# A change to a kernel

A Trainium2 kernel in raw Bass. Each change is traced through the code before it is run; then its result is given, and at the end why.

## The inputs

From the reference program:

~~~python
kernel_name = 'mk_adaln_d2_jaxref_r4_fc2bb1'
~~~

The reference program's inputs, by name, type and shape:

~~~text
L0_attn_x: float32 [4, 1024, 256]
L0_attn_wq_w: float32 [256, 256]
L0_attn_wq_b: float32 [256]
L0_attn_wk_w: float32 [256, 256]
L0_attn_wk_b: float32 [256]
L0_attn_wv_w: float32 [256, 256]
L0_attn_wv_b: float32 [256]
L0_attn_wo_w: float32 [256, 256]
L0_attn_wo_b: float32 [256]
L0_attn_qn_w: float32 [16]
L0_attn_kn_w: float32 [16]
L0_ffn_gate_v: float32 [8, 256]
L0_ffn_gate_g: float32 [8]
L0_ffn_gate_b: float32 [8]
L0_ffn_w1_v: float32 [8, 1024, 256]
L0_ffn_w1_g: float32 [8, 1024]
L0_ffn_b1: float32 [8, 1024]
L0_ffn_w2_v: float32 [8, 256, 1024]
L0_ffn_w2_g: float32 [8, 256]
L0_ffn_b2: float32 [8, 256]
L0_c: float32 [4, 256]
L0_wmod: float32 [256, 1536]
L1_attn_Wqkv: float32 [256, 768]
L1_attn_bqkv: float32 [768]
L1_attn_Wproj: float32 [256, 256]
L1_attn_bproj: float32 [256]
L1_ffn_ln_g: float32 [256]
L1_ffn_ln_b: float32 [256]
L1_ffn_rW: float32 [256, 8]
L1_ffn_rb: float32 [8]
L1_ffn_W1: float32 [8, 256, 512]
L1_ffn_b1: float32 [8, 512]
L1_ffn_W2: float32 [8, 512, 256]
L1_ffn_b2: float32 [8, 256]
L1_c: float32 [4, 256]
L1_wmod: float32 [256, 1536]
~~~

## The kernel

This version passes the check below. Parts that the changes do not touch are left out, as marked.

~~~python
from contextlib import ExitStack
import numpy as np
import concourse.bass as bass
from concourse import mybir
ACT = mybir.ActivationFunctionType
ALU = mybir.AluOpType
AX = mybir.AxisListType
F32 = mybir.dt.float32
BF16 = mybir.dt.bfloat16
F16 = mybir.dt.float16
U32 = mybir.dt.uint32
I32 = mybir.dt.int32
P = 128
B, L, D = 4, 1024, 256
LAYERS = 2
N_TOK = B * L
TILES = N_TOK // P
TPB = L // P
DC = D // P
HEADS, HD = 16, 16
HG = 4
STEPS = B * HEADS // HG
WINDOW = 64
EXPERTS = 8
ROWS = 256
XT = 2 * N_TOK // ROWS + EXPERTS - 1
META = 8
# ... lines 28 to 33 stand in the diff
GROUP = 64
QK_SCALE = 16.0
AUG = 4096.0
QK = 4
HALF = 512
HT = HALF // P
def constants():
    r = np.arange(P)
    out = {}
    out["c_ident"] = np.eye(P, dtype=np.float32)
    out["c_heads"] = (r[:, None] // HD == r[None, :] // HD).astype(np.float32)
    out["c_swap"] = ((r[:, None] ^ 1) == r[None, :]).astype(np.float32)
    q, k = r[:, None], r[None, :]
    causal = np.where(k <= q, 0.0, NEG).astype(np.float32)
    out["c_causal"] = causal
    prev = np.where(q - (k - P) < WINDOW, 0.0, NEG)
    diag = np.where((k <= q) & (q - k < WINDOW), 0.0, NEG)
    out["c_window"] = np.concatenate([prev, diag], 1).astype(np.float32)
    out["c_iota"] = np.tile(np.arange(64, dtype=np.float32), (P, 1))
    out["c_before"] = (r[:, None] < r[None, :]).astype(np.float32)
    inv = (1.0 / np.float32(10000.0) ** (np.arange(0, HD, 2, dtype=np.float32) / np.float32(HD))).astype(np.float32)
    ang = (np.arange(L, dtype=np.float32)[None, :] * inv[(r % HD) // 2][:, None]).astype(np.float32)
    sign = np.where(r % 2 == 0, -1.0, 1.0).astype(np.float32)[:, None]
    out["c_rope"] = (QK_SCALE * np.stack([np.cos(ang), np.sin(ang) * sign], 1)).astype(np.float32)
    meta = np.zeros((P, TILES, 4), np.float32)
    meta[:, :, 0] = np.arange(TILES)[None, :] * P + r[:, None]
    meta[:, :, 1] = np.arange(TILES)[None, :] // TPB
    out["c_meta"] = meta.reshape(P, TILES * 4)
    null = np.zeros((P, 2, 4), np.float32)
# ... lines 63 to 74 left out
class Program:
# ... lines 76 to 78 left out
    def sb(self, ctx, name, shape, dt=F32):
        return ctx.enter_context(self.nc.sbuf_tensor(name, shape, dt))
    def ps(self, ctx, name, shape, dt=F32):
        return ctx.enter_context(self.nc.psum_tensor(name, shape, dt))
    def sem(self, ctx, name):
        handle = ctx.enter_context(self.nc.semaphore(name))
        ctx.callback(lambda: self.nc.gpsimd.sem_clear(handle))
        return handle
# ... lines 87 to 97 left out
    def resident(self, ctx):
        self.x = self.sb(ctx, "x_res", [P, TILES, D])
        self.ident = self.sb(ctx, "ident", [P, P])
        self.ident_bf = self.sb(ctx, "ident_bf", [P, P], BF16)
        self.ident_h = self.sb(ctx, "ident_h", [P, P], F16)
        self.causal = self.sb(ctx, "causal", [P, P], BF16)
        self.window = self.sb(ctx, "window", [P, 2 * P], BF16)
# ... lines 105 to 116 left out
    def setup(self):
        nc, d = self.nc, self.dram
        with ExitStack() as ctx:
# ... lines 120 to 142 left out
            with nc.Block() as block:
# ... lines 144 to 163 left out
                def _(pool):
                    pool.memset(spare[:, :, :], 0.0).then_inc(spare_set, 1)
                    pool.wait_ge(const_in, 48)
                    pool.tensor_copy(self.ident_bf[:, :], self.ident[:, :]).then_inc(cast, 1)
                    pool.tensor_copy(self.ident_h[:, :], self.ident[:, :]).then_inc(cast, 1)
                    pool.tensor_copy(self.causal[:, :], stage[:, 0:P]).then_inc(cast, 1)
                    pool.tensor_copy(self.window[:, :], stage[:, P:3 * P]).then_inc(cast, 1)
# ... lines 171 to 175 left out
                def _(dve):
                    dve.wait_ge(sig, 1)
                    nc.vector.tensor_tensor(sT[:, :, :, :], cT[:, :, :, :], sgm[:, :, :, :], ALU.mult).then_inc(silu, 1)
                    for l in range(2):
# ... lines 180 to 184 left out
                        nc.vector.tensor_scalar(mod_row[:, l, 3, :], kind[:, 4, :], 1.0, None, ALU.add).then_inc(row_ready, 1)
# ... lines 186 to 188 left out
                        nc.vector.tensor_scalar(s, s, -1.0, None, ALU.add).then_inc(gate_ch, 1)
# ... lines 190 to 193 left out
                    for l in range(2):
                        dve.wait_ge(col_mm, l + 1)
                        cols = pcol[:, l, 0:12 * B].rearrange("p (m b) -> p m b", b=B)
                        nc.vector.tensor_copy(self.mod_col[:, l, :, :], cols).then_inc(mod_ch, 1)
                        dve.wait_ge(mod_ch, 2 * l + 1)
                        ca = self.mod_col[:, l, :, :].rearrange("p (g six) b -> p g six b", six=6)[:, :, 2:4, :]
                        nc.vector.tensor_scalar(ca, ca, 1.0, None, ALU.add).then_inc(mod_ch, 1)
                @block.tensor
                def _(pe):
# ... lines 203 to 209 left out
                    for l in range(2):
                        pe.wait_ge(mod_ready, l + 1)
                        for m in range(12):
                            tr = nc.tensor.transpose(pcol[:, l, m * B:(m + 1) * B], mod[:, l, m * P:(m + 1) * P], self.ident[0:B, 0:B])
                        tr.then_inc(col_mm, 1)
    def project(self, layer):
        nc, d = self.nc, self.dram
        rope = layer == 1
        with ExitStack() as ctx:
# ... lines 219 to 235 left out
            hT = sb("hT", [P, 2, DC, HALF])
            raw = sb("raw", [P, 2, HALF]) if not rope else None
            u = sb("u", [P, 4, HALF])
            side = sb("side", [P, 2, HALF])
            rn = sb("rn", [P, 2, HALF]) if rope else sb("rn", [P, 4, HT * HEADS_CH])
            wide = sb("wide", [P, HALF]) if not rope else None
            un = sb("un", [P, 4, HALF])
            part = sb("part", [P, 4, 2, HALF], F16)
# ... lines 244 to 271 left out
            with nc.Block() as block:
                @block.sync
                def _(sp):
# ... lines 275 to 279 left out
                    with nc.allow_non_contiguous_dma(reason="bias and norm columns"):
# ... lines 281 to 287 left out
                        else:
                            for j, n in enumerate("qkv"):
                                sp.dma_start(w[:, :, j * D:(j + 1) * D], d[f"L0_attn_w{n}_wT"].rearrange("(c p) n -> p c n", p=P)).then_inc(w_in, 16)
                            for j, n in enumerate("qk"):
# ... lines 292 to 300 left out
                    def slot(b, k):
# ... lines 302 to 308 left out
                        if at := unit(b, k, LAST):
                            n, q = UNITS * at[0] + at[1], at[1]
                            sp.wait_ge(lo_ready, n + 1)
                            sp.dma_start(pd[:, q % QK, :, bass.ds((2 * at[0] + q // QK) * HALF, HALF)], part[:, q % 4, :, :]).then_inc(part_out[q % 4], 16)
# ... lines 313 to 318 left out
                def _(pool):
# ... lines 320 to 323 left out
                    def slot(b, k):
# ... lines 325 to 330 left out
                        if rope and (at := unit(b, k, 1)):
# ... lines 332 to 336 left out
                            nc.gpsimd.tensor_tensor(side[:, q % 2, :], u[:, q % 4, :], cs[:, 0, half * HALF:(half + 1) * HALF], ALU.mult).then_inc(side_ready, 1)
                        if at := unit(b, k, LAST):
                            n, q = UNITS * at[0] + at[1], at[1]
                            pool.wait_ge(hi_ready, n + 1)
                            nc.gpsimd.tensor_tensor(part[:, q % 4, 1, :], un[:, q % 4, :], part[:, q % 4, 0, :], ALU.subtract).then_inc(lo_ready, 1)
                    run(pool, slot)
                @block.vector
                def _(dve):
# ... lines 345 to 349 left out
                    def slot(b, k):
# ... lines 351 to 364 left out
                        if at := unit(b, k, 1):
# ... lines 366 to 370 left out
                            nc.vector.tensor_tensor(vt[:, half, t, :, 0:HD], pv[:, q % 2, 0:D].rearrange("p (h e) -> p h e", e=HD),
                                                    bv[:, :].rearrange("p (h e) -> p h e", e=HD), ALU.add).then_inc(v_ready, 1)
# ... lines 373 to 377 left out
                        if norm:
                            n, q = UNITS * norm[0] + norm[1], norm[1]
                            dve.wait_ge(stats_ready, n + 1)
                            dve.sem_inc(stats_seen, 1)
                            nc.vector.bn_aggr(mv[:, q % 4, :], stats[:, q % 2, :]).then_inc(mv_ready, 1)
                        if at := unit(b, k, 2):
# ... lines 384 to 388 left out
                            else:
                                nc.vector.tensor_tensor(rn[:, q % 2, :], pax[:, q % 2, :], cs[:, 1, half * HALF:(half + 1) * HALF], ALU.mult).then_inc(mean_ready, 1)
# ... lines 391 to 398 left out
                        if rope and (at := unit(b, k, 2)):
# ... lines 400 to 404 left out
                            nc.vector.tensor_tensor(un[:, q % 4, :], side[:, q % 2, :], rn[:, q % 2, :], ALU.add).then_inc(un_ready, 1)
# ... lines 406 to 414 left out
                def _(act):
                    act.wait_ge(w_in, constants_in)
                    act.wait_ge(vt_set, 3)
                    def slot(b, k):
                        if not rope and (at := unit(b, k, 4)):
# ... lines 420 to 423 left out
                            nc.scalar.activation(wide[:, :].rearrange("p (g e) -> p g e", e=HD), rn[:, q % 4, :].unsqueeze(2).broadcast_to([P, HT * HEADS_CH, HD]),
# ... lines 425 to 460 left out
                        if at := unit(b, k, HIGH):
# ... lines 462 to 466 left out
                            nc.scalar.activation(part[:, q % 4, 0, :], un[:, q % 4, :], ACT.Copy).then_inc(hi_ready, 1)
                    run(act, slot)
                @block.tensor
                def _(pe):
                    pe.wait_ge(w_in, constants_in)
                    def slot(b, k):
                        if at := unit(b, k, 2 - AHEAD):
# ... lines 474 to 477 left out
                            for c in range(DC):
                                tr = nc.tensor.transpose(ptr[:, q % 2, c * P:(c + 1) * P], xn[:, q % 4, c * P:(c + 1) * P], self.ident[:, :])
                            tr.then_inc(tr_done, 1)
# ... lines 481 to 513 left out
                        if not rope and (at := unit(b, k, 4)):
# ... lines 515 to 518 left out
                            for t in range(HT):
                                mm = nc.tensor.matmul(pax[:, 1, t * P:(t + 1) * P], wide[:, t * P:(t + 1) * P], self.ident[:, :], start=True, stop=True)
                            mm.then_inc(spread_done, 1)
                    run(pe, slot)
    def max_units(self, layer):
        out = []
        for i in range(TPB):
            if layer == 0:
                for h0 in (0, 2):
                    out.append((i, (h0, h0 + 1), max(0, i * P - WINDOW), (i + 1) * P, 0))
                continue
            n = (i + 1) * P
            for heads in ([(0, 1)] if n <= HALF // 2 else [(0,), (1,)]):
                for part in range(1 if n <= HALF else 2):
                    for h0 in (0, 2):
                        out.append((i, tuple(h0 + h for h in heads), part * HALF, min(n, HALF * part + HALF), part))
        return out
    def exp_units(self, layer):
        out = []
        for c in range(2):
            unit = []
            for j in range(TPB):
                lo, hi = j * P, (L if layer else (j + 1) * P + WINDOW)
                lo, hi = max(lo, HALF * c), min(hi, HALF * c + HALF)
                if lo < hi:
                    unit.append((j, lo - HALF * c, hi - HALF * c))
            out.append(unit)
        return out
    def attend(self, layer):
        nc = self.nc
        with ExitStack() as ctx:
            T = f"a{layer}_"
            SETS = 4
            NPB = 4
            sb = lambda n, s, t=F32: self.sb(ctx, T + n, s, t)
            sem = lambda n: self.sem(ctx, T + n)
            Ks = [sb(f"Ks{i}", [GROUP + KAUG, HG // 2, L], F16) for i in range(SETS)]
            Qs = [sb(f"Qs{i}", [GROUP + KAUG, HG // 2, L], F16) for i in range(SETS)]
            V4 = [sb(f"V4{i}", [P, TPB, HG, 2 * HD]) for i in range(SETS)]
            probs = sb("probs", [P, NPB, HG, HALF])
            mx = sb("mx", [P, 2, 2, HG, TPB])
            nmr = sb("nmr", [P, HG * TPB])
            nms = sb("nms", [P, 2, HG * TPB], F16)
# ... lines 562 to 567 stand in the diff
            pacc = self.ps(ctx, T + "pacc", [P, 512])
            aug_in = sem("aug_in")
            kq_in = [sem(f"kq_in{i}") for i in range(SETS)]
            max_in = [sem(f"max_in{i}") for i in range(SETS)]
# ... lines 572 to 577 stand in the diff
            NM = len(maxu)
            halves = self.exp_units(layer)
            expu, of_v = [], []
            for c in range(2):
                for k, (j, q0, q1) in enumerate(halves[c]):
                    per = 2 if q1 - q0 <= HALF // 2 else 1
                    heads = (0, 2) if per == 2 else (0, 2, 1, 3)
                    of_v.append(range(len(expu), len(expu) + len(heads)))
                    expu += [(c, k, j, q0, q1, h, per) for h in heads]
            NE = len(expu)
            NV = len(of_v)
            E0 = len(halves[0])
            assert SETS * NV % NPB == 0
            cuts = []
            for v in range(NV):
                c, k, j, q0, q1, _, _ = expu[of_v[v][0]]
                off, parts = c * HALF + q0 - j * P, []
                if off == 0:
                    parts.append((q0, q0 + P, True))
                if layer == 0:
                    parts.append((q0 + max(0, WINDOW - off), q1, False))
                cuts.append((off, parts))
            cut_v = [v for v in range(NV) if cuts[v][1]]
            NC = len(cut_v)
            twice_v = [v for v in range(NV) if len(cuts[v][1]) == 2]
            LATE = 2
            seq = []
            for v in range(NV):
                seq += [("st", u) for u in of_v[v][::2]]
                seq.append(("pv", v - LATE))
                if v == LATE:
                    seq.append(("oT", 1))
                if v == E0 + LATE:
                    seq.append(("oT", 0))
            NP = NM // 2
            EARLY = round(NP * (0.45 if layer else 0.6))
# ... lines 614 to 620 stand in the diff
            for item in seq:
                plan.append(item)
                if item[0] != "st":
                    continue
                act_sum += act_cost(item[1])
                while m < NP and (dve_sum + dve_cost[m] / 2) * act_all <= act_sum * dve_all:
                    plan.append(("max", order[m]) if m < NP - EARLY else ("early", order[m]))
                    dve_sum += dve_cost[m]
                    m += 1
                    if m == NP - EARLY:
                        plan.append(("nm", 0))
                        nm_at = act_sum
                if nm_at is not None and act_sum > nm_at + TURN * act_all:
                    plan.append(("nmT", 0))
                    nm_at = None
            assert m == NP and ("nmT", 0) in plan
            copy_at = 2 * sum(kind == "st" for kind, _ in plan[:plan.index(("nmT", 0))]) - 1
            ring_s, ring_m = [], []
            for kind, a in plan:
                if kind == "st":
                    ring_s += [("st", a), ("st", a + 1)]
                elif kind == "nmT":
                    ring_s.append(("nmT", 0))
                elif kind in ("max", "early"):
                    ring_m += [(kind, 2 * a), (kind, 2 * a + 1)]
                elif kind == "oT":
                    ring_m.append(("oT", a))
            RS, RM = len(ring_s), len(ring_m)
# ... lines 649 to 656 left out
                g = par * length + at
                n = next(n for n in range(1, 2 * banks) if ring[g - n] == ring[g])
                return (0, at - n) if n <= at else (1, at - n + length)
            def free_s(pe, par, s, unit):
                ago, r = before(par, ring_s.index(unit), RS, NBS)
                if isinstance(s, int) and ring_s[r][0] == "nmT" and s - ago == STEPS - 1:
                    more, r = before((par - ago) % SETS, r, RS, NBS)
                    ago += more
                kind, u = ring_s[r]
                if isinstance(s, int) and s < ago:
                    return
                if kind == "st":
                    pe.wait_ge(exp_done, NE * (s - ago) + u + 1)
                else:
                    pe.wait_ge(nmp_ready, s - ago + 2)
            def free_m(pe, par, s, unit):
                r = ring_m.index(unit) - NBM
                ago = 0 if r >= 0 else 1
                kind, a = ring_m[r]
                if isinstance(s, int) and s == 0 and (ago or (kind, a) == ("oT", 1)):
                    pe.wait_ge(m_done, NM + 2 * EARLY + (r if ago else r - NBM) + 1)
                elif kind == "oT":
                    pe.wait_ge(norm_done, 2 * (s - ago) + 2 - a)
                else:
                    n = NM + 2 * EARLY + NM * (s - ago) + nth_max[r] + 1
                    if isinstance(s, int):
                        n = min(n, NM * STEPS)
                    pe.wait_ge(m_done, n)
# ... lines 685 to 691 stand in the diff
                pd = self.parts_d[layer]
                for dst, base, slots in ((Qs[par], 0, SLOT_Q), (Ks[par], D, SLOT_K)):
                    for r in range(2):
                        row = bass.ds(hg * (HG * HD) + base + r * (2 * HD), 2 * HD)
                        for s, part in enumerate(slots):
                            src = pd[part, row, bass.ds(b * L, L)].rearrange("(g e) n -> e g n", e=HD)
                            sp.dma_start(dst[r * GROUP + s * HD:r * GROUP + (s + 1) * HD, :, :], src).then_inc(kq_in[par], 16)
                vsrc = self.v_d[layer][bass.ds(b * L, L), bass.ds(hg * (HG * 2 * HD), HG * 2 * HD)].rearrange("(t p) n -> p t n", p=P)
                sp.dma_start(V4[par][:, :, :, :].rearrange("p t h e -> p t (h e)"), vsrc).then_inc(kq_in[par], 16)
            def send_max(eng, par, s):
                eng.wait_ge(nmp_ready, s + 1)
                for r in range(2):
                    for p in range(2):
                        row = r * GROUP + KROWS + p
                        eng.dma_start(Qs[par][row:row + 1, :, :].rearrange("a h (i q) -> a (h i) q", q=P), nmp[2 * TPB * r:2 * TPB * (r + 1), p, :]).then_inc(max_in[par], 16)
            def pe_max(pe, at, par, s, pair, body=None):
# ... lines 708 to 714 stand in the diff
                        pe.wait_ge(m_done, NM * s + u - NBM + 1)
                    for k, h in enumerate(hs):
                        mm = nc.tensor.matmul(pmx[:, at[n], k * cols:(k + 1) * cols], rows(Qs, par, h, KROWS)[:, i * P:(i + 1) * P],
                                              rows(Ks, par, h, KROWS)[:, k0:k1], start=(k == 0), stop=not diag, skip_group_check=True)
                    if not diag:
# ... lines 720 to 730 stand in the diff
                    mm = nc.tensor.matmul(pst[0:HG * TPB, at, p * P:(p + 1) * P], nms[:, p, :], self.ident_h[:, :], start=True, stop=True, skip_group_check=True)
                mm.then_inc(nmT_done, 1)
            def pe_st(pe, par, s, first):
                for u in (first, first + 1):
                    c, k, j, q0, q1, h0, per = expu[u]
                    free_s(pe, par, s, ("st", u))
                    g0, g1 = c * HALF + q0, c * HALF + q1
                    for n in range(per):
                        mm = nc.tensor.matmul(pst[:, bank_s(par, ("st", u)), n * (q1 - q0):(n + 1) * (q1 - q0)], rows(Ks, par, h0 + n, KAUG)[:, j * P:(j + 1) * P],
                                              rows(Qs, par, h0 + n, KAUG)[:, g0:g1], start=True, stop=True, skip_group_check=True)
                    mm.then_inc(st_done, 1)
            def pe_pv(pe, par, s, v):
                c, k, j, q0, q1, _, _ = expu[of_v[v][0]]
                pe.wait_ge(exp_done, NE * s + of_v[v][-1] + 1)
                if v in cut_v:
                    pe.wait_ge(cut_done, NC * s + cut_v.index(v) + 1)
                if k == 0 and used(2 * s + c):
                    pe.wait_ge(acc_out, 2 * s + c)
                for h in range(HG):
                    mm = nc.tensor.matmul(pacc[32 * h:32 * h + 32, q0:q1], V4[par][:, j, h, :], probs[:, (par * NV + v) % NPB, h, q0:q1],
                                          start=(k == 0), stop=(k == len(halves[c]) - 1), skip_group_check=True)
                mm.then_inc(pv_done, 1)
            def pe_oT(pe, s, c, at):
                pe.wait_ge(acc_out, 2 * s + c + 1)
                for t in range(4):
                    tr = nc.tensor.transpose(pmx[:, at, t * P:(t + 1) * P], oT[:, t * P:(t + 1) * P], self.ident[:, :])
                tr.then_inc(oT_done, 1)
            def pe_body(pe, par, b, ahead):
                s = SETS * b + par
                for kind, a in plan:
                    if kind == "st":
                        pe_st(pe, par, s, a)
                    elif kind == "pv" and a >= 0:
                        pe_pv(pe, par, s, a)
                    elif kind == "pv" and used(s):
                        pe_pv(pe, (par - 1) % SETS, s - 1, NV + a)
                    elif kind == "oT" and used(s + 1 - a):
                        free_m(pe, par, s, (kind, a))
                        pe_oT(pe, s - a, a, bank_m(par, (kind, a)))
                    elif ahead > 0 and kind == "max":
                        pe_max(pe, [bank_m(par, (kind, 2 * a + n)) for n in range(2)], (par + 1) % SETS, s + 1, a, (par, s, kind))
                    elif ahead > 1 and kind == "early":
                        if a == 0:
                            pe.wait_ge(kq_in[(par + 2) % SETS], 16 * loads * (b + (par + 2) // SETS) + 16 * loads)
                        pe_max(pe, [bank_m(par, (kind, 2 * a + n)) for n in range(2)], (par + 2) % SETS, s + 2, a, (par, s, kind))
                    elif ahead > 0 and kind == "nmT":
                        free_s(pe, par, s, ("nmT", 0))
                        pe_nmT(pe, s + 1, bank_s(par, ("nmT", 0)))
            def dve_max(dve, at, par, s, pair):
                for n, u in enumerate((2 * pair, 2 * pair + 1)):
# ... lines 781 to 786 stand in the diff
                if layer:
                    dve.wait_ge(m_done, NM * s + NM)
                    nc.vector.tensor_tensor(mx[:, par % 2, 0, :, 4:8], mx[:, par % 2, 0, :, 4:8], mx[:, par % 2, 1, :, 4:8], ALU.min).then_inc(nm_ready, 1)
            def pool_split(pool, par, s):
                if layer:
                    pool.wait_ge(nm_ready, s + 1)
                else:
                    pool.wait_ge(m_done, NM * s + NM)
                if used(s):
                    pool.wait_ge(nmT_done, s)
                nm = mx[:, par % 2, 0, :, :].rearrange("p h i -> p (h i)")
                nc.gpsimd.tensor_scalar(nmr[:, :], nm, 1.0 / AUG, None, ALU.mult).then_inc(split, 1)
                pool.wait_ge(split, 2 * s + 1)
                nc.gpsimd.tensor_copy(nms[:, 0, :], nmr[:, :]).then_inc(split, 1)
                pool.wait_ge(split, 2 * s + 2)
                nc.gpsimd.tensor_tensor(nms[:, 1, :], nmr[:, :], nms[:, 0, :], ALU.subtract).then_inc(nms_ready, 1)
            def pool_cut(pool, par, s, v):
                off, parts = cuts[v]
                buf = (par * NV + v) % NPB
                q0 = expu[of_v[v][0]][3]
                pool.wait_ge(exp_done, NE * s + of_v[v][-1] + 1)
                for n, (c0, c1, causal) in enumerate(parts):
                    if n:
                        ins.then_inc(cut, 1)
                        pool.wait_ge(cut, len(twice_v) * s + twice_v.index(v) + 1)
                    p = probs[:, buf, :, c0:c1]
                    first = off + c0 - q0
                    if causal:
                        ins = nc.gpsimd.affine_select(p, p, [[0, HG], [1, c1 - c0]], ALU.is_ge, 0.0, base=first, channel_multiplier=-1)
# ... lines 816 to 828 left out
            def dve_norm(dve, s, c, tile, col, at):
                dve.wait_ge(oT_done, 2 * s + c + 1)
                dve.wait_ge(norm_done, 2 * s + c + 1)
                src = pmx[:, at, :].rearrange("p (t h e) -> p t h e", t=4, e=2 * HD)
                nc.vector.reciprocal(rden[:, :, :], src[:, :, :, HD]).then_inc(norm_ch, 1)
                dve.wait_ge(norm_ch, 2 * s + c + 1)
                dst = self.attn[:, bass.ds(tile, 4), bass.ds(col, HG * HD)].rearrange("p t (h e) -> p t h e", e=HD)
                nc.vector.tensor_tensor(dst, src[:, :, :, 0:HD], rden[:, :, :].unsqueeze(3).broadcast_to([P, 4, HG, HD]), ALU.mult).then_inc(norm_done, 1)
# ... lines 837 to 853 left out
            def act_step(act, hg, s, ahead):
                for u, (c, k, j, q0, q1, h, per) in enumerate(expu):
                    v = next(i for i, us in enumerate(of_v) if u in us)
# ... lines 857 to 859 left out
                    src = pst[:, bank_s(hg, ("st", u)), 0:per * (q1 - q0)].rearrange("p (h n) -> p h n", h=per)
                    nc.scalar.activation(probs[:, (hg * NV + v) % NPB, h:h + per, q0:q1], src, ACT.Exp, scale=HD ** -0.5 / QK_SCALE ** 2).then_inc(exp_done, 1)
# ... lines 862 to 867 left out
            with nc.Block() as block:
                @block.gpsimd
                def _(pool):
# ... lines 871 to 877 left out
                    for s in range(STEPS):
                        if s < XT * ROWS // (A * P):
# ... lines 880 to 882 left out
                            fill = zero[:, :, :].bitcast(U32).rearrange("p a n -> p (a n)").unsqueeze(1).broadcast_to([P, A // 2, WIDE])
# ... lines 884 to 887 left out
                def _(sp):
# ... lines 889 to 892 left out
                    with sp.Fori(0, B - 1) as b:
                        for hg in range(SETS):
# ... lines 895 to 901 left out
                            sp.sem_inc(step_over, 1)
                    load(sp, SETS - 1, B - 1, SETS - 1)
                    for s in range(STEPS - SETS, STEPS - 1):
                        send_max(sp, (s + 1) % SETS, s + 1)
                @block.tensor
                def _(pe):
                    pe.wait_ge(kq_in[0], 16 * loads)
                    first = lambda s, u: [(NM * s + u + n - NM - 2 * EARLY) % NBM for n in range(2)]
                    for a in range(NP):
                        pe_max(pe, first(0, 2 * a), 0, 0, a)
                    pe_nmT(pe, 0, 0)
                    pe.wait_ge(kq_in[1], 16 * loads)
                    for a in range(EARLY):
                        pe_max(pe, first(1, 2 * a), 1, 1, a)
                    pe.wait_ge(aug_in, 16 * SETS * 2)
                    def turn(b, last):
                        for hg in range(SETS):
                            pe.wait_ge(max_in[hg], 64 * b + 64)
                            pe_body(pe, hg, b, SETS - 1 - hg if last else 2)
                    turn(0, False)
                    with pe.Fori(1, B - 1) as b:
                        turn(b, False)
                    turn(B - 1, True)
                    for v in range(NV - LATE, NV):
                        pe_pv(pe, SETS - 1, STEPS - 1, v)
                    pe.wait_ge(m_done, NM * STEPS)
                    pe.wait_ge(norm_done, 2 * STEPS)
                    pe_oT(pe, STEPS - 1, 1, 0)
# ... lines 930 to 935 stand in the diff
                    dve.sem_inc(norm_done, 1)
                    for a in range(EARLY):
                        dve_max(dve, first(1, 2 * a), 1, 1, a)
                    def turn(b, last):
                        for hg in range(SETS):
                            dve_step(dve, hg, b, SETS - 1 - hg if last else 2)
                    turn(0, False)
                    with dve.Fori(1, B - 1) as b:
                        turn(b, False)
                    turn(B - 1, True)
                    dve_norm(dve, STEPS - 1, 1, TPB * (B - 1) + 4, (SETS - 1) * HG * HD, 0)
                @block.scalar
                def _(act):
                    for i in range(SETS):
                        for r in range(2):
                            act.dma_start(Ks[i][r * GROUP + KROWS:r * GROUP + KAUG, :, :].rearrange("a h n -> a (h n)"), self.dram["c_aug"]).then_inc(aug_in, 16)
                    act_nm(act, 0, 0)
                    send_max(act, 0, 0)
                    def turn(b, last):
                        for hg in range(SETS):
                            act_step(act, hg, SETS * b + hg, SETS - 1 - hg if last else 2)
                    turn(0, False)
                    with act.Fori(1, B - 1) as b:
                        turn(b, False)
                    turn(B - 1, True)
                    act_sums(act, STEPS - 1, 1)
    def out_project(self, layer):
        nc, d = self.nc, self.dram
        with ExitStack() as ctx:
# ... lines 965 to 969 left out
            at = sb("at", [P, 2, 2, D])
# ... lines 971 to 974 left out
            py = self.ps(ctx, T + "py", [P, 2, 512])
# ... lines 976 to 991 left out
            with nc.Block() as block:
# ... lines 993 to 1013 left out
                def _(pe):
                    pe.wait_ge(w_in, 48)
                    def slot(b, k):
                        if u := at_unit(b, k, 0):
# ... lines 1018 to 1021 left out
                            for t in range(2):
                                for c in range(DC):
                                    tr = nc.tensor.transpose(ptr[:, h, (t * DC + c) * P:(t * DC + c + 1) * P], at[:, h, t, c * P:(c + 1) * P], self.ident[:, :])
                            tr.then_inc(tr_done, 1)
# ... lines 1026 to 1036 left out
                def _(dve):
                    dve.wait_ge(w_in, 48)
                    def slot(b, k):
                        if u := at_unit(b, k, 1):
# ... lines 1041 to 1044 left out
                            nc.vector.tensor_tensor(y[:, h, :, :], py[:, h, :].rearrange("p (t n) -> p t n", t=2),
                                                    bo[:, :].unsqueeze(1).broadcast_to([P, 2, D]), ALU.add).then_inc(y_ready, 1)
                            dve.wait_ge(y_ready, n + 1)
                            nc.vector.tensor_tensor(y[:, h, :, :], y[:, h, :, :], gate[:, bass.ds(ub, 1), :].broadcast_to([P, 2, D]), ALU.mult).then_inc(gated, 1)
                            dve.wait_ge(gated, n + 1)
                            nc.vector.tensor_tensor(pair(self.x, n), pair(self.x, n), y[:, h, :, :], ALU.add).then_inc(x_done, 1)
# ... lines 1051 to 1079 left out
    def moe_weights(self, layer):
# ... lines 1081 to 1084 left out
        with ExitStack() as ctx:
# ... lines 1086 to 1109 left out
            with nc.Block() as block:
# ... lines 1111 to 1148 left out
                def _(act):
                    act.sem_inc(ss2, 2)
# ... lines 1151 to 1171 left out
                def _(pe):
# ... lines 1173 to 1175 left out
                    pe.sem_inc(root, 2)
# ... lines 1177 to 1194 left out
                def _(dve):
                    if normed:
                        dve.wait_ge(g2_in, 16)
                        dve.sem_inc(s2_ready, 2)
# ... lines 1199 to 1215 left out
                    if normed:
# ... lines 1217 to 1219 left out
                        nc.vector.tensor_tensor(sum1[:, 0, :], sum1[:, 0, :], sum1[:, 1, :], ALU.add).then_inc(sum_ready, 1)
# ... lines 1221 to 1228 left out
    def moe_input(self, layer):
        nc, d, T = self.nc, self.dram, self.T
        twice = layer == 1
        with ExitStack() as ctx:
# ... lines 1233 to 1235 left out
            NORMS = 2 if twice else 1
# ... lines 1237 to 1278 left out
            with nc.Block() as block:
                @block.gpsimd
                def _(pool):
# ... lines 1282 to 1285 left out
                    def slot(b, k):
                        if twice and (u := at(b, k, 1)):
# ... lines 1288 to 1291 left out
                            pool.sem_inc(lo_next, 1)
                            nc.gpsimd.tensor_tensor(gh[:, h, :, :], zs[:, 0, h, :, :],
                                                    rows[:, 2, bass.ds(ub, 1), :].broadcast_to([P, HT, D]), ALU.mult).then_inc(gh_ready, 1)
                        if u := at(b, k, FINAL):
                            n, h, _ = u
                            pool.wait_ge(hi_done, n + 1)
                            pool.sem_inc(lo_next, 1)
# ... lines 1299 to 1302 left out
                def _(sp):
# ... lines 1304 to 1308 left out
                    for j, kind in enumerate(KINDS):
# ... lines 1310 to 1320 left out
                def _(act):
# ... lines 1322 to 1327 left out
                    def slot(b, k):
                        for i in range(NORMS):
                            if u := at(b, k, i):
# ... lines 1331 to 1341 left out
                                for t in range(HT):
                                    src = self.x[:, bass.ds(HT * n + t, 1), :].rearrange("p a d -> p (a d)") if i == 0 else zs[:, 0, h, t, :]
                                    nc.scalar.activation(zs[:, i, h, t, :], src, ACT.Identity, bias=shift[:, i, h, t:t + 1], scale=rstd[:, i, h, t:t + 1]).then_inc(normed[i], 1)
# ... lines 1345 to 1353 left out
                def _(pe):
# ... lines 1355 to 1361 left out
                    def slot(b, k):
                        if u := at(b, k, FINAL):
# ... lines 1364 to 1367 left out
                            for t in range(HT + 1):
                                if t < HT:
                                    for c in range(DC):
                                        tr = nc.tensor.transpose(ptr[:, t % 2, c * P:(c + 1) * P], zs[:, NORMS - 1, h, t, c * P:(c + 1) * P], self.ident[:, :])
                                    tr.then_inc(tr_done, 1)
                                if t >= 1:
                                    pe.wait_ge(zT_ready, HT * n + t)
                                    for c in range(DC):
                                        mm = nc.tensor.matmul(plg[:, h, (t - 1) * EXPERTS:t * EXPERTS], zT[:, (t - 1) % 2, c, :], self.gw[:, c, :],
                                                              start=(c == 0), stop=(c == DC - 1), skip_group_check=True)
# ... lines 1378 to 1380 left out
                def _(dve):
# ... lines 1382 to 1393 left out
                    def moments(i, n, h):
                        for t in range(HT):
                            src = self.x[:, bass.ds(HT * n + t, 1), :].rearrange("p a d -> p (a d)") if i == 0 else zs[:, 0, h, t, :]
                            nc.vector.bn_stats(stats[:, i, t, :], src).then_inc(stats_ready[i], 1)
                        dve.wait_ge(stats_ready[i], HT * n + HT)
                        dve.sem_inc(stats_seen[i], 1)
# ... lines 1400 to 1408 left out
                    def scale(i, n, h, ub):
                        z = zs[:, i, h, :, :]
                        if i == 0:
                            by, plus = (rows[:, j, bass.ds(ub, 1), :].broadcast_to([P, HT, D]) for j in (1, 0))
                        else:
                            by, plus = (lnr[:, j, :].unsqueeze(1).broadcast_to([P, HT, D]) for j in (0, 1))
# ... lines 1415 to 1417 left out
                        nc.vector.tensor_tensor(z, z, plus, ALU.add).then_inc(z_ready[i], 1)
                    def slot(b, k):
# ... lines 1420 to 1425 left out
                        if twice:
# ... lines 1427 to 1429 left out
                            if u := at(b, k, 2):
# ... lines 1431 to 1434 left out
                                nc.vector.tensor_tensor(xh, xh, gh[:, h, :, :], ALU.add).then_inc(x_ready, 1)
                            if u := at(b, k, 1):
                                inverse(1, *u[:2])
                        if u := at(b, k, FINAL + 1):
# ... lines 1439 to 1441 left out
                            src = plg[:, h, 0:HT * EXPERTS].rearrange("p (t e) -> p t e", e=EXPERTS)
                            erow = lambda a: a[:, :].unsqueeze(1).broadcast_to([P, HT, EXPERTS])
                            if not twice:
                                nc.vector.tensor_tensor(lt[:, h, :, :], src, erow(self.gs), ALU.mult).then_inc(lt_ready, 1)
                                dve.wait_ge(lt_ready, n + 1)
                                src = lt[:, h, :, :]
                            nc.vector.tensor_tensor(out, src, erow(self.gb), ALU.add).then_inc(lg_out, 1)
                    run(dve, slot)
    def moe_route(self, layer):
        nc, d, T = self.nc, self.dram, self.T
        TE = TILES * EXPERTS
        with ExitStack() as ctx:
# ... lines 1454 to 1458 left out
            te = {n: sb("te_" + n, [P, TILES, EXPERTS]) for n in ("eq", "oh1", "oh2", "mask")}
            et = {n: sb("et_" + n, [P, EXPERTS, TILES]) for n in ("cnt", "sum", "slot")}
            best = sb("best", [P, 2, TILES])
            at = sb("at", [P, TILES])
# ... lines 1463 to 1475 left out
            with nc.Block() as block:
# ... lines 1477 to 1489 left out
                def _(pe):
# ... lines 1491 to 1493 left out
                    mask = te["mask"][:, :, :].rearrange("p t e -> p e t")
                    nc.tensor.matmul(pw[:, 0:TE], low[:, :], mask, start=True, stop=True)
                    nc.tensor.matmul(pc[:, 0:TE], ones[:, 0:P], mask, start=True, stop=True).then_inc(sums, 1)
                @block.vector
                def _(dve):
# ... lines 1499 to 1505 left out
                    eq, oh1, oh2, mask, tmp = (te[k][:, :, :] for k in ("eq", "oh1", "oh2", "mask", "tmp"))
                    over_e = lambda a: a.unsqueeze(2).broadcast_to([P, TILES, EXPERTS])
                    over_t = lambda a: a.unsqueeze(1).broadcast_to([P, TILES, EXPERTS])
                    dve.wait_ge(const_in, 32)
                    dve.wait_ge(ones_set, 1)
                    link(ts(i99[:, :], iota[:, 0:EXPERTS], -99.0, None, ALU.add))
                    def choose(src, k, oh):
                        link(nc.vector.tensor_reduce(best[:, k, :], src, AX.X, ALU.max))
                        link(tt(eq, src, over_e(best[:, k, :]), ALU.is_equal))
# ... lines 1515 to 1518 left out
                    link(nc.vector.scalar_tensor_tensor(out=tmp, in0=oh1, scalar=-1e38, in1=lg, op0=ALU.mult, op1=ALU.add))
                    choose(tmp, 1, oh2)
                    tt(mask, oh1, oh2, ALU.add).then_inc(mask_ready, 1)
                    if layer == 1:
                        tt(tmp, lg, over_e(best[:, 0, :]), ALU.subtract).then_inc(shifted, 1)
                        dve.wait_ge(ex_ready, 1)
                        link(nc.vector.tensor_reduce(at[:, :], tmp, AX.X, ALU.add))
                        link(nc.vector.reciprocal(at[:, :], at[:, :]))
                        link(tt(tmp, tmp, over_e(at[:, :]), ALU.mult))
                        for k, oh in enumerate((oh1, oh2)):
                            link(tt(eq, tmp, oh, ALU.mult))
                            link(nc.vector.tensor_reduce(self.wt[:, k, :], eq, AX.X, ALU.add))
                        link(tt(at[:, :], self.wt[:, 0, :], self.wt[:, 1, :], ALU.add))
                        link(ts(at[:, :], at[:, :], 1e-8, None, ALU.max))
                        link(nc.vector.reciprocal(at[:, :], at[:, :]))
                        link(tt(self.wt[:, :, :], self.wt[:, :, :], at[:, :].unsqueeze(1).broadcast_to([P, 2, TILES]), ALU.mult))
# ... lines 1535 to 1540 left out
                    link(nc.vector.tensor_tensor_scan(flat(tot), ones[:, 0:TE], flat(cnt), 0.0, ALU.mult, ALU.add))
# ... lines 1542 to 1545 left out
                    link(tt(cmp16[:, :, :], ne.unsqueeze(2).broadcast_to([P, EXPERTS, M]), thr[:, :].unsqueeze(1).broadcast_to([P, EXPERTS, M]), ALU.is_gt))
                    link(nc.vector.tensor_reduce(ne, cmp16[:, :, :], AX.X, ALU.add))
                    link(nc.vector.tensor_tensor_scan(incl, ones[:, 0:EXPERTS], ne, 0.0, ALU.mult, ALU.add))
# ... lines 1549 to 1551 left out
                    link(tt(slot, slot, base.unsqueeze(2).broadcast_to([P, EXPERTS, TILES]), ALU.add))
                    link(tt(flat(slot), flat(slot), pw[:, 0:TE], ALU.add))
                    for k, oh in enumerate((oh1, oh2)):
                        link(tt(eq, oh, slot.rearrange("p e t -> p t e"), ALU.mult))
                        link(nc.vector.tensor_reduce(fl[:, k, :], eq, AX.X, ALU.add))
                    link(nc.vector.tensor_copy(self.slot[:, :, :], fl[:, :, :]))
                    E1 = EXPERTS - 1
                    link(tt(cmpj[:, :, :], e8["incl"][:, 0:E1].unsqueeze(1).broadcast_to([P, XT, E1]), iota[:, 0:XT].unsqueeze(2).broadcast_to([P, XT, E1]), ALU.is_le))
                    link(nc.vector.tensor_reduce(oj, cmpj[:, :, :], AX.X, ALU.add))
                    link(nc.vector.tensor_copy(self.owner[:, :], oj))
    def moe_tiles(self, layer):
# ... lines 1563 to 1565 left out
        with ExitStack() as ctx:
# ... lines 1567 to 1586 left out
            py = self.ps(ctx, T + "py", [P, 2, 512])
# ... lines 1588 to 1595 left out
            with nc.Block() as block:
# ... lines 1597 to 1619 left out
                def _(pool):
# ... lines 1621 to 1627 left out
                    def add_rows(j):
                        if j or layer:
                            pool.wait_ge(acc_out, acc0 + 32 * j)
                        for a in range(2):
                            pool.wait_ge(yb_ready, 2 * j + a + 1)
                            pool.indirect_dma_start(self.x_d[:, :], bass.IndirectOffsetOnAxis(ap=rowid[:, j, 0, a:a + 1], axis=0),
                                                    y[:, j % 2, a, :], None, compute_op=ALU.add).then_inc(acc_out, 16)
# ... lines 1635 to 1641 left out
                def _(pe):
                    def turned(j, par, n_in):
                        pe.wait_ge(x_in[par], n_in)
                        for hl in range(2):
                            for c in range(DC):
                                for a in range(2):
                                    o = ((hl * DC + c) * 2 + a) * P
                                    tr = nc.tensor.transpose(pt[:, par, o:o + P], xr[:, par, a, hl * D + c * P:hl * D + (c + 1) * P], self.ident_h[:, :])
                        tr.then_inc(tr_done, 1)
                    def first(j, par):
                        e = nc.tensor.value_load(self.owner[0:1, bass.ds(j, 1)], min_val=0, max_val=EXPERTS - 1)
                        pe.wait_ge(xT_ready, j + 1)
                        for m in range(NH):
# ... lines 1655 to 1657 left out
                            for c in range(DC):
                                for i, (wp, xp) in enumerate(PAIRS):
                                    mm = nc.tensor.matmul(ph[:, (G * par + g) % 4, q * ROWS:(q + 1) * ROWS], self.w1[:, bass.ds(e, 1), c, wp, m * P:(m + 1) * P].rearrange("p a n -> p (a n)"),
                                                          xT[:, par, xp, c, :], start=(c == 0 and i == 0), stop=(c == DC - 1 and i == 2), skip_group_check=True)
                            mm.then_inc(h_done, 1)
                    def second(j, par):
                        e = nc.tensor.value_load(self.owner[0:1, bass.ds(j, 1)], min_val=0, max_val=EXPERTS - 1)
                        for a in range(2):
                            pe.wait_ge(y_taken, 2 * j + a + 1)
                            for m in range(NH):
                                if a == 0 and m % 2 == 0:
                                    pe.wait_ge(lo_done, G * j + m // 2 + 3)
                                for i, (wp, hp) in enumerate(PAIRS):
# ... lines 1671 to 1689 left out
                def _(act):
                    act.sem_inc(act_done, 8)
# ... lines 1692 to 1709 left out
                def _(dve):
                    dve.sem_inc(lo_done, 2)
                    dve.sem_inc(y_taken, 2)
                    dve.wait_ge(b2_in, 16)
                    def out(j, par, half):
# ... lines 1715 to 1718 left out
                        for a in range(2):
                            dve.wait_ge(y_done, 2 * j + a + 1)
                            src = py[:, a, 0:D]
                            if layer == 0:
                                nc.vector.tensor_tensor(ys[:, a, :], src, self.s2[:, bass.ds(e, 1), :].rearrange("p a n -> p (a n)"), ALU.mult).then_inc(ys_ready, 1)
                                dve.wait_ge(ys_ready, 2 * j + a + 1)
                                src = ys[:, a, :]
                            nc.vector.tensor_tensor(y[:, par, a, :], src, b2[:, bass.ds(e, 1), :].rearrange("p a n -> p (a n)"), ALU.add).then_inc(y_taken, 1)
# ... lines 1727 to 1788 left out
~~~

## The check

Each version is built for the chip and then run in the instruction-level simulator with its race detector on. The run must end, and the outputs must be finite and agree with the reference within bounds. A version can fail by a data race, a semaphore race, a deadlock, NaN or inf, wrong values, a read of memory that it has not written, or a refusal by the build. The simulator fills memory that was never written with NaN and refuses most reads of bytes that still belong to an earlier tile.

## Change 1, to the kernel above

~~~diff
--- before.py
+++ after.py
@@ -28,6 +28,7 @@
 WIDE = 2 * D + META
 EPS = 1e-5
 NEG = -1e30
+BIG = 3e38
 SLOTS = 3
 KROWS = SLOTS * HD
 KAUG = KROWS + 2
@@ -562,6 +563,8 @@
             nmp = sb("nmp", [HG * TPB, 2, P], F16)
             oT = sb("oT", [P, HALF])
             rden = sb("rden", [P, 4, HG])
+            cover = sb("cover", [P, HALF], BF16) if layer else self.window
+            CW = HALF if layer else 2 * P
             NBS, NBM = 3, 4
             pst = self.ps(ctx, T + "pst", [P, NBS, 512])
             pmx = self.ps(ctx, T + "pmx", [P, NBM, 512])
@@ -572,6 +575,7 @@
             s_done, m_done, nm_ready, split, nms_ready, nmT_done, nmp_ready = (sem(n) for n in ("s_done", "m_done", "nm_ready", "split", "nms_ready", "nmT_done", "nmp_ready"))
             st_done, exp_done, cut, cut_done, pv_done, acc_out, oT_done, norm_ch, norm_done = (
                 sem(n) for n in ("st_done", "exp_done", "cut", "cut_done", "pv_done", "acc_out", "oT_done", "norm_ch", "norm_done"))
+            cover_set, seen = sem("cover_set"), sem("seen")
             zero, zeroed = sb("zero", [P, 2, WIDE], F16), sem("zeroed")
             step_over = sem("step_over")
             maxu = self.max_units(layer)
@@ -614,7 +618,10 @@
             TURN = 0.08 if layer else 0.16
             order = list(range(EARLY, NP)) + list(range(EARLY))
             heads_of = lambda u: len(maxu[u][1])
-            dve_cost = [2 * (heads_of(2 * p) * (maxu[2 * p][3] - maxu[2 * p][2]) + 64) for p in order]
+            diagonal = lambda u: maxu[u][3] == (maxu[u][0] + 1) * P
+            covered = lambda u: diagonal(u) and (layer == 0 or heads_of(u) == 1)
+            reductions = lambda u: heads_of(u) if covered(u) else 1
+            dve_cost = [2 * (heads_of(2 * p) * (maxu[2 * p][3] - maxu[2 * p][2]) + 64 * reductions(2 * p)) for p in order]
             act_cost = lambda u: 2 * (expu[u][6] * (expu[u][4] - expu[u][3]) + 64)
             act_all, dve_all = sum(act_cost(a) for kind, a in seq if kind == "st"), sum(dve_cost)
             plan, m, act_sum, dve_sum, nm_at = [], 0, 0, 0, None
@@ -685,7 +692,6 @@
             def rows(a, par, h, count):
                 g = GROUP * (h // 2)
                 return a[par][g:g + count, h % 2, :]
-            mask = self.causal if layer else self.window
             loads = 4 * SLOTS + 1
             SLOT_Q, SLOT_K = (0, 0, 1), (0, 1, 0)
             def load(sp, par, b, hg):
@@ -708,7 +714,7 @@
                 for n, u in enumerate((2 * pair, 2 * pair + 1)):
                     i, hs, k0, k1, part = maxu[u]
                     cols = k1 - k0
-                    diag = k1 == (i + 1) * P
+                    diag = diagonal(u) and not covered(u)
                     if body is not None:
                         free_m(pe, body[0], body[1], (body[2], u))
                     elif used(NM * s + u - NBM + 1):
@@ -720,11 +726,9 @@
                         mm.then_inc(s_done, 1)
                 if diag:
                     nh = len(hs)
-                    wide = P if layer else cols
-                    m = mask[:, :] if layer else mask[:, 2 * P - cols:2 * P]
                     for n in range(2):
-                        out = pmx[:, at[n], 0:nh * cols].rearrange("p (h n) -> p h n", n=cols)[:, :, cols - wide:cols]
-                        nc.tensor.matmul(out, self.ident_bf[:, :], m.unsqueeze(1).broadcast_to([P, nh, wide]), start=False, stop=True, skip_group_check=True).then_inc(s_done, 1)
+                        out = pmx[:, at[n], 0:nh * cols].rearrange("p (h n) -> p h n", n=cols)[:, :, cols - P:cols]
+                        nc.tensor.matmul(out, self.ident_bf[:, :], self.causal[:, :].unsqueeze(1).broadcast_to([P, nh, P]), start=False, stop=True, skip_group_check=True).then_inc(s_done, 1)
             def pe_nmT(pe, s, at):
                 pe.wait_ge(nms_ready, s + 1)
                 for p in range(2):
@@ -781,6 +785,14 @@
                     i, hs, k0, k1, part = maxu[u]
                     dve.wait_ge(s_done, NM * s + u + 1)
                     cols = k1 - k0
+                    if covered(u):
+                        dve.sem_inc(seen, 1)
+                        for k, h in enumerate(hs):
+                            src = pmx[:, at[n], k * cols:(k + 1) * cols]
+                            tr = nc.vector.tensor_tensor_reduce(src, src, cover[:, CW - cols:CW],
+                                                                -1.0, BIG, ALU.add, ALU.min, mx[:, par % 2, part, h, i:i + 1])
+                        tr.then_inc(m_done, 1)
+                        continue
                     src = pmx[:, at[n], 0:len(hs) * cols].rearrange("p (h n) -> p h n", n=cols)
                     nc.vector.tensor_reduce(mx[:, par % 2, part, hs[0]:hs[0] + len(hs), i], src, AX.X, ALU.max, negate=True).then_inc(m_done, 1)
             def dve_nm(dve, par, s):
@@ -930,6 +942,10 @@
                 @block.vector
                 def _(dve):
                     first = lambda s, u: [(NM * s + u + n - NM - 2 * EARLY) % NBM for n in range(2)]
+                    if layer:
+                        nc.vector.memset(cover[:, 0:HALF - P], 0.0).then_inc(cover_set, 1)
+                        nc.vector.tensor_copy(cover[:, HALF - P:HALF], self.causal[:, :]).then_inc(cover_set, 1)
+                        dve.wait_ge(cover_set, 2)
                     for a in range(NP):
                         dve_max(dve, first(0, 2 * a), 0, 0, a)
                     dve_nm(dve, 0, 0)
~~~

### Trace

1. Hunks in order.
 - `BIG = 3e38` is a new constant.
 - `cover` is a bf16 SBUF tile [P, 512] in layer 1 and an alias of `self.window` in layer 0. `CW` is 512 or 256.
 - Semaphores `cover_set` and `seen` are new.
 - `diagonal`, `covered` and `reductions` are new, and `dve_cost` feeds the plan, hence the `ring_m` and `ring_s` order.
 - The `mask` name goes.
 - `pe_max` gets a new `diag`, so `stop` and the place of the `s_done` increment move.
 - The mask matmul is left with `self.causal` only.
 - `dve_max` gets a `tensor_tensor_reduce` branch that reads and writes `pmx`, reads `cover` and writes one column of `mx`.
 - The vector prologue fills `cover` in layer 1.

2. Which units are covered? In layer 0 every unit is `(i, (h0, h0+1), max(0, i*P-64), (i+1)*P, 0)`, so all 16 are diagonal and covered, with two heads each. In layer 1, i=0 and 1 have n=128 and 256 and heads in pairs: diagonal, not covered, mask matmul kept. For i=2 and 3, single heads end at n=384 and 512: covered. For i=4..7, part 0 ends at 512, which is not 640..1024: not diagonal, plain reduce. Part 1 runs from 512 to n: covered, cols 128..512. The remaining mask matmul is thus reached only in layer 1, where the old `m` was `self.causal` with width P. The new line is the same there.

3. Mask columns. In layer 0, i=0, cols=128 gives `cover[:, 128:256]`, the diagonal half of the window. For i=1, cols=192, k0=64 gives `cover[:, 64:256]`. These are the slices that `mask[:, 2 * P - cols:2 * P]` took. In layer 1, i=2 takes `cover[:, 128:512]`: zeros to column 383, then causal for keys 256..383. For i=3 it is the full 512; for i=4 part 1, cols=128 is causal alone; for i=7 part 1 it is all 512 again. The last 128 columns are the diagonal block every time.

4. Does PE post as many `s_done` increments as DVE waits for? With `diag` false, the branch under `if not diag:` posts one on the last matmul of the unit; with `diag` true, the loop over n posts one for each unit. Both units of a pair share i and the number of heads, so the last `diag` speaks for both. DVE waits `NM * s + u + 1`, one per unit. Counts agree, and TensorE completes matmuls in program order, so head 0 of a unit is written as well.

5. Accumulation bits. In layer 0 a unit now issues head 0 with start=True, stop=True and head 1 with start=False, stop=True. Does head 1 add onto stale data? The Trainium skill's page on PSUM says `first_mm` clears the bits of the whole bank in the written quadrants, and that `last_mm` has no effect. Head 1 uses disjoint columns (192..383 where cols is 192), so it finds clear bits and overwrites. `skip_group_check=True` stands on the matmul. No later mask matmul needs those bits.

6. Arithmetic. The operands are scale -1.0, seed BIG, op0 add, op1 min. Read as (score + cover) times -1 and then a minimum from 3e38, a kept element gives -score, a masked one about 1e30, and the minimum is -max, what `ALU.max, negate=True` gave. 3e38 is below the fp32 maximum, and each row keeps its own diagonal key, so the seed never survives. Were the scale applied to the first input alone, the result would be ruined; the Trainium skill does not give this operand order, which leaves a small doubt.

7. Operands. in0 is fp32 PSUM, in1 is bf16 SBUF: one PSUM tensor input, as allowed. The output is fp32 into PSUM, a 4-byte dtype. Output and in0 coincide exactly, and a PSUM operand excludes the two-port mode, so an element is read before its own place is written. `src` is [P, cols], `cover` [P, cols], the accumulator [P, 1] in fp32. Two heads of 192 columns take 1536 bytes, inside one bank.

8. Can PE reuse the bank under the new DVE write? Both `free_m` and the prologue wait on `m_done`, which counts whole units, and `tr.then_inc(m_done, 1)` stands on the last head. Head 0's instruction in layer 0 has no increment. The ScalarE/VectorE queues are strict FIFO, and the Vector page holds the next op until the pipe empties, so the second completion should cover the first, its `mx` column included. The two instructions touch disjoint PSUM columns and disjoint `mx` words, so nothing between them needs a wait. A detector demanding an increment from each instruction would object; this is the thinnest place.

9. Readers of `mx`. In layer 0, `pool_split` waits `m_done` for NM*s+NM; in layer 1, `dve_nm` waits the same count and posts `nm_ready`. In layer 1 covered units have one head, so each writes one column and posts. For s=0 the count is NM, for s=15 it is 16*NM. The rewrite of `mx[par % 2]` two steps later has the old place in the plan; the body of `dve_step` is left out.

10. Does the plan move? In layer 1 `reductions` is always 1, so costs are unchanged. In layer 0 the costs go from 640/896 to 768/1024, with totals 6912 and 7936. The order is 5,6,7,0,1,2,3,4. Old midpoints as fractions: .065, .194, .324, .435, .546, .676, .806, .935. New: .065, .194, .323, .435, .548, .677, .806, .935. The st items cost 896,896,896,640,384,896,896,896,640, total 7040, cumulative .127, .255, .382, .473, .527, .655, .782, .909, 1. Each midpoint lands after the same st as before. `nm_at` is therefore equal, and the rings and the waits computed from them stay as they were. No new cycle arises.

11. Who writes `cover` before its first read? In layer 1, memset on 0..383 and tensor_copy on 384..511, each incrementing `cover_set`, then `dve.wait_ge(cover_set, 2)` ahead of the first `dve_max`. Both writers and all readers are on VectorE. `self.causal` and `self.window` were filled by the pool in the setup block, `setup` being another Block. In layer 0 `cover_set` is never raised and never awaited.

12. `seen` is raised only by DVE and never awaited, so no wait can be met by a wrong increment. It stands between the `s_done` wait and the reduce, and its count stays at or below the unit count of `s_done`. Clearing happens at context exit, after the Block.

13. Space grows by 1 KiB per partition in layer 1. The resident total cannot be formed from the printed lines. The name `mask` is no longer used in printed attend code.

14. Weighing. Nothing found leads to a fault. The riskiest new access is head 0's unsignalled read-and-write of `pmx`, with its `mx` column, in layer 0. It is closed by `tr.then_inc(m_done, 1)` on the following instruction of the same FIFO engine. Behind it stand the scale order of `tensor_tensor_reduce` and a possible builder objection. The forecast is that the version passes.

Verdict before the run: it passes the check (chance of passing: 81 in 100).

### Result

The version passed the check. It also gave the right result on a Trainium2 chip.

## Why change 1 passed

A near version failed with a data race:

~~~text
RaceCondition: Single-core race (core 0)
WRITE(a0_waste) without proper synchronization with prior op WRITE(a0_waste) which is DVE instruction #309, but this WRITE is only synchronized with DVE instructions through #308.
[cut]
~~~

From that version to this one:

~~~diff
--- before.py
+++ after.py
@@ -566,5 +566,4 @@
             cover = sb("cover", [P, HALF], BF16) if layer else self.window
             CW = HALF if layer else 2 * P
-            waste = sb("waste", [P, HALF], BF16)
             NBS, NBM = 3, 4
             pst = self.ps(ctx, T + "pst", [P, NBS, 512])
@@ -577,5 +576,5 @@
             st_done, exp_done, cut, cut_done, pv_done, acc_out, oT_done, norm_ch, norm_done = (
                 sem(n) for n in ("st_done", "exp_done", "cut", "cut_done", "pv_done", "acc_out", "oT_done", "norm_ch", "norm_done"))
-            cover_set = sem("cover_set")
+            cover_set, seen = sem("cover_set"), sem("seen")
             zero, zeroed = sb("zero", [P, 2, WIDE], F16), sem("zeroed")
             step_over = sem("step_over")
@@ -788,6 +787,8 @@
                     cols = k1 - k0
                     if covered(u):
+                        dve.sem_inc(seen, 1)
                         for k, h in enumerate(hs):
-                            tr = nc.vector.tensor_tensor_reduce(waste[:, 0:cols], pmx[:, at[n], k * cols:(k + 1) * cols], cover[:, CW - cols:CW],
+                            src = pmx[:, at[n], k * cols:(k + 1) * cols]
+                            tr = nc.vector.tensor_tensor_reduce(src, src, cover[:, CW - cols:CW],
                                                                 -1.0, BIG, ALU.add, ALU.min, mx[:, par % 2, part, h, i:i + 1])
                         tr.then_inc(m_done, 1)
~~~

The easiest place to break was the mandatory elementwise output of each `tensor_tensor_reduce`; only the `mx` column is wanted. This version writes it over its own input: `src = pmx[:, at[n], k * cols:(k + 1) * cols]` is both output and in0. Two heads of a unit write disjoint columns. Before a bank is written again, PE waits on `m_done`, raised by `tr.then_inc(m_done, 1)`, and DVE then waits on `s_done`, so successive DVE writes to the same bytes are ordered through PE.

The near version sent every such output to `waste[:, 0:cols]`, one tile starting at column 0. In layer 0 a unit has two heads; both write the same bytes, with no wait between them. The message names `a0_waste`, prior op DVE instruction #309, the later write synchronized only through #308. The pair is likely two neighbouring covered reductions; the message does not name the second.

The rule comes from the message: DVE program order alone does not order two writes to the same bytes. The Trainium skill measures only same-engine read-after-write as unsafe without a semaphore. `seen` is never awaited; whether its removal would matter is not run.

The trace in hindsight. The forecast was right. Step 8 decided it: disjoint PSUM columns and `mx` words between heads, and `m_done` before the bank is reused.

One reason in step 8 is false: "the Vector page holds the next op until the pipe empties, so the second completion should cover the first". The skill calls that drain a start-to-start gap, not a data-visibility fence, and says an op that is not held starts earlier. Strict FIFO, which the skill states on its PSUM and TensorE pages, remains.

The costs, totals and midpoints of step 10 recount correctly. Step 9 leaned on the left-out body of `dve_step`. The result settles the doubts on the scale order of `tensor_tensor_reduce`, on the unsignalled head 0 instruction for this checker, on space, and on the build.

To carry over. When a fused VectorE reduction must also write an elementwise result nobody reads, check where it goes: successive writes to the same bytes of a shared scratch tile need a wait or an explicit drain between them, while overwriting the instruction's own PSUM input can rely on the existing bank-reuse semaphores if the instructions between waits touch disjoint columns.
